# A change to a kernel

A Trainium2 kernel in raw Bass. Each change is traced through the code before it is run; then its result is given, and at the end why.

## The inputs

The reference program's inputs, by name, type and shape:

~~~text
x: float32 [6250, 256]
src: int32 [200000]
dst: int32 [200000]
edge_attr_128: float32 [200000, 128]
node_vec1: float32 [6250, 1]
node_vec1_n2: float32 [6250, 1]
L0_gnn_z_in: float32 [512, 256]
L0_gnn_z_out: float32 [512, 256]
L0_gnn_W_cent: float32 [1, 256]
L0_gnn_b_cent: float32 [256]
L0_gnn_W_vor: float32 [1, 256]
L0_gnn_b_vor: float32 [256]
L0_gnn_W_sum: float32 [128, 256]
L0_gnn_b_sum: float32 [256]
L0_ffn_router_w: float32 [8, 256]
L0_ffn_w1: float32 [8, 256, 256]
L0_ffn_b1: float32 [8, 256]
L0_ffn_w2: float32 [8, 256, 256]
L0_ffn_b2: float32 [8, 256]
L1_gnn_Wq: float32 [256, 256]
L1_gnn_bq: float32 [256]
L1_gnn_Wk: float32 [256, 256]
L1_gnn_bk: float32 [256]
L1_gnn_Wv: float32 [256, 256]
L1_gnn_bv: float32 [256]
L1_gnn_Wo: float32 [256, 256]
L1_gnn_bo: float32 [256]
L1_ffn_Wr: float32 [256, 8]
L1_ffn_br: float32 [8]
L1_ffn_W1: float32 [8, 256, 512]
L1_ffn_b1: float32 [8, 512]
L1_ffn_W2: float32 [8, 512, 256]
L1_ffn_b2: float32 [8, 256]
L1_ffn_gamma: float32 [256]
L1_ffn_beta: float32 [256]
~~~

## The kernel

This version passes the check below. Parts that the changes do not touch are left out, as marked.

~~~python
from contextlib import ExitStack
import concourse.bass as bass
from concourse import mybir
F32 = mybir.dt.float32
BF16 = mybir.dt.bfloat16
I32 = mybir.dt.int32
U32 = mybir.dt.uint32
ALU = mybir.AluOpType
ACT = mybir.ActivationFunctionType
AX = mybir.AxisListType
P = 128
N = 6250
E = 200000
D = 256
FE = 128
NB = -(-N // P)
LASTP = N - (NB - 1) * P
CB = 7
NC = NB // CB
CN = CB * P
HEADS = 8
HD = D // HEADS
KW = 2 * D
VW = D + HEADS
SW = D + 2 * HEADS
BIG = 1.0e30
NE = 8
DEG = 511
F2 = 512
EPS = 1e-5
LP = 125
EC = E // LP
KC = 2048
KEYS = P * KC
NODE0 = 1000
SPARE = NB * P
PADBIT = 13
DUMMY = ((SPARE + NODE0) << 18) | (1 << PADBIT)
GB = 8
NP1 = 3
EDGE_CUT = (0, 253, 760, 1600)
PART_COLS = (248, 496, 824)
PART_START = (0, 248, 744)
PART_BITS = (8, 9, 10)
PART_KEYS = (0, P << 8, (P << 8) + (P << 9))
L1 = sum(PART_COLS)
LM = max(PART_COLS)
B1 = L1 // GB
RING1 = 4
RING_OH = 10
HI = 50
# ... lines 52 to 58 stand in the diff
ROWS = P * RP
RB = 4
SB = RB * S
B2 = RP // RB
RINGQ = 2
RINGS = 4
PAIR = 2
B2G = -(-B2 // PAIR)
RINGK = 4
BEHIND = 2
AHEAD = 6
STROWS = ROWS + P + 1
QROWS = ROWS + NB * P
PADS = 3
class Steps:
    def __init__(self, eng, sem):
        self.eng, self.sem, self.n = eng, sem, 0
    def add(self, ins):
        ins.then_inc(self.sem, 1)
        self.n += 1
    def wait(self):
        self.eng.wait_ge(self.sem, self.n)
    def then(self, ins):
        self.add(ins)
        self.wait()
    def enter(self, i, per):
        self.start, self.base = self.n, i * per
        self.per = per
class Mem:
    pass
def allocate(nc, ctx):
    m = Mem()
    def sb(name, shape, dt=F32):
        return ctx.enter_context(nc.sbuf_tensor(name, shape, dt))
    m.sem = lambda name: ctx.enter_context(nc.semaphore(name))
    m.sort_sems = [m.sem(name) for name in ("sort_steps", "sort_turned", "sort_halves")]
    m.gathered = [m.sem(f"rows_gathered{r}") for r in range(2 * RING1)]
    m.bank = [ctx.enter_context(nc.psum_tensor(f"bank{k}", [P, 512], F32)) for k in range(8)]
    m.iota = sb("iota", [P, P])
    m.pidx = sb("pidx", [P, 1])
    m.ident = sb("ident", [P, P])
# ... lines 100 to 106 stand in the diff
    m.lastpos = sb("lastpos", [P, NP1, NB], I32)
    m.haspart = sb("haspart", [P, NP1, NB])
    m.lastrow = sb("lastrow", [P, NB], I32)
    m.firstrow = sb("firstrow", [P, NB], I32)
    m.zidx = sb("zidx", [P, 2, NB], I32)
    m.idx2 = sb("idx2", [P, L2], I32)
    m.padneg = sb("padneg", [P, L2])
    m.goes = sb("goes", [P, RP])
    m.reset = sb("reset", [P, RP])
    m.last2 = sb("last2", [P, 3])
    m.q0idx = sb("q0idx", [P, 1], I32)
    m.big = sb("big", [P, 47552])
    return m
def cut(region, at, *dims, dt=None):
    size = 1
    for d in dims:
        size *= d
    words = size // 2 if dt == BF16 else size
    v = region[:, at:at + words]
    assert at + words <= region.shape[1], (at, words, region.shape)
    if dt is not None:
        v = v.bitcast(dt)
    names = "abcd"[:len(dims)]
    if len(dims) > 1:
        v = v.rearrange(f"p ({' '.join(names)}) -> p {' '.join(names)}", **{n: d for n, d in zip(names, dims)})
    return v, at + words
class SortPlan:
    def __init__(self, bufs, bits, places, before=None):
        self.bits, self.width = bits, 1 << bits
        self.base, self.turn0, self.half0 = (before.done, before.turn_done, before.half_done) if before else (0, 0, 0)
        self.bufs = [x[:, 0:self.width] for x in bufs]
        self.places = places
        self.bw = min(512, self.width // 2)
        self.banks = self.width // self.bw
        self.in_rows = bits * (bits + 1) // 2
        self.final = 1 + self.in_rows + sum(2 + bits + j for j in range(7))
        self.done = self.base + self.final
# ... lines 144 to 155 left out
def sort_vector(dve, v, plan, flip, half, s_step, s_turn, s_half, copies):
# ... lines 157 to 167 left out
    def step(d, mirrored):
        dve.wait_ge(s_step, plan.base + n)
# ... lines 170 to 191 left out
    for j in range(7):
        dve.wait_ge(s_step, plan.base + n)
# ... lines 194 to 198 left out
        to = plan.buf(n + 1)
# ... lines 200 to 218 left out
        to = plan.buf(n + 1)
# ... lines 220 to 240 left out
def sort_tensor_steps(pe, m, plan, s_step, s_turn):
    bank, per = plan.places, plan.bw // P
    for j in range(7):
        yield plan.flipped(j)
        x = plan.buf(plan.flipped(j))
        pe.wait_ge(s_step, plan.base + plan.flipped(j))
# ... lines 247 to 252 left out
        pe.wait_ge(s_step, plan.base + plan.turned(j))
# ... lines 254 to 269 left out
def layout_first(m):
    z = Mem()
    at = 0
    z.x, at = cut(m.big, at, KC)
    z.y, at = cut(m.big, at, KC)
    z.half, at = cut(m.big, at, 1024)
    z.src, at = cut(m.big, at, EC, dt=I32)
    z.dst, at = cut(m.big, at, EC, dt=I32)
    z.eid, at = cut(m.big, at, EC, dt=I32)
    z.t1, at = cut(m.big, at, LM + 1, dt=I32)
    z.idx1, at = cut(m.big, at, L1, dt=I32)
    z.goes1, at = cut(m.big, at, L1)
    z.last1, at = cut(m.big, at, NP1, 3)
    z.prev1, at = cut(m.big, at, 1, dt=I32)
    z.pint, at = cut(m.big, at, 1, dt=I32)
    z.bits, at = cut(m.big, at, 8, dt=I32)
    z.rows, at = cut(m.big, at, RING1, GB, FE)
    z.zeros, at = cut(m.big, at, 1024)
    z.iota_jt, at = cut(m.big, at, P, GB, dt=BF16)
    z.zb, at = cut(m.big, at, P, dt=BF16)
    z.nlo, at = cut(m.big, at, EC, dt=BF16)
    z.nhi, at = cut(m.big, at, EC, dt=BF16)
    z.onehots = []
    for r in range(RING_OH - 2):
        q, at = onehot_layout(m, at)
# ... lines 295 to 299 left out
    z.saved, at = cut(m.big, at, NP1 - 1, FE)
    z.hist, at = cut(m.big, at, NP1 + 1, P)
    z.cum, at = cut(m.big, at, NP1 + 1, P)
    z.nrow, at = cut(m.big, at, P)
    z.nrow_i, at = cut(m.big, at, P, dt=I32)
    z.ends, at = cut(m.big, at, NP1 + 1)
    z.offs, at = cut(m.big, at, NP1 + 1)
    z.table, at = cut(m.big, at, NP1 + 1, P, dt=I32)
    z.trash, at = cut(m.big, at, 2, P, dt=I32)
    z.node, at = cut(m.big, at, NB)
    z.turned, at = cut(m.big, at, 2 * NP1 + 3, 64)
    z.tmp, at = cut(m.big, at, 2, NB)
    z.padk, at = cut(m.big, at, NB, dt=I32)
    z.t2, at = cut(m.big, at, L2 + 1, dt=I32)
    z.prev2, at = cut(m.big, at, 1, dt=I32)
    z.rown, at = cut(m.big, at, RP)
    z.rowi, at = cut(m.big, at, RP, dt=I32)
    z.tails = []
    for _part in range(NP1):
        q, at = tail_layout(m, at, FE)
        z.tails.append(q)
# ... lines 321 to 324 left out
    q.lo, at = cut(m.big, at, P, GB, dt=BF16)
    q.hi, at = cut(m.big, at, HI, GB, dt=BF16)
# ... lines 327 to 335 left out
    at, n = PART_START[part], PART_COLS[part]
# ... lines 337 to 341 left out
    st.add(v.tensor_scalar(z.last1[:, part, 0:2], keys[:, n - 1:n + 1], float(-NODE0), None, ALU.add))
    st.then(v.tensor_scalar(z.last1[:, part, 2:3], z.prev1, float(-NODE0), None, ALU.add))
def store_keys(q, t, plan, part, s_keys):
    keys = t["keys1"][PART_KEYS[part]:PART_KEYS[part] + (P << PART_BITS[part])]
    q.dma_start(keys.rearrange("(p k) -> p k", p=P), plan.buf(plan.final).bitcast(I32)).then_inc(s_keys, 16)
def load_places(q, t, z, part, s_loaded):
    at, n = PART_KEYS[part], PART_COLS[part]
    q.dma_start(z.t1[:, 0:n + 1], bass.AP(tensor=t["keys1"].tensor, offset=at, ap=[[n, P], [1, n + 1]])).then_inc(s_loaded, 16)
    q.dma_start(z.prev1[1:P, :], bass.AP(tensor=t["keys1"].tensor, offset=at + n - 1, ap=[[n, P - 1], [1, 1]]),
                allow_slow_non_contiguous=True).then_inc(s_loaded, 16)
def sort_plans(z, bank):
    plans = []
    for bits in PART_BITS:
        plans.append(SortPlan((z.x, z.y), bits, bank[0:2], plans[-1] if plans else None))
    return plans, SortPlan((z.x, z.y), 11, bank[0:2] + bank[4:6], plans[-1])
def sort_edges_by_source(nc, m, t, w, z, f):
    sem = m.sem
    (plan, *_later), _all = sort_plans(z, m.bank)
    s_pc, s_cst = sem("const_steps"), sem("consts_ready")
    s_set, s_in, s_in2, s_dve = sem("index_tiles_set"), sem("sources_loaded"), sem("destinations_loaded"), sem("key_steps")
    s_step, s_turn, s_half = m.sort_sems
    s_keys, s_t1 = sem("keys1_stored"), sem("keys1_loaded")
    with nc.Block() as block:
        @block.gpsimd
        def _(pool):
            st = Steps(pool, s_pc)
            st.add(pool.iota(z.eid, [[1, EC]], base=0, channel_multiplier=EC))
            st.add(pool.iota(z.pint, [[0, 1]], base=0, channel_multiplier=1))
            st.add(pool.memset(m.ident[:, :], 0.0))
            st.add(pool.memset(m.ones[:, :], 1.0))
            st.wait()
            pool.affine_select(out=m.ident[:, :], in_=m.ident[:, :], compare_op=ALU.not_equal, fill=1.0,
                               base=0, pattern=[[-1, P]], channel_multiplier=1).then_inc(s_cst, 1)
            st.add(pool.affine_select(out=m.above[:, :], in_=m.ones[:, :], compare_op=ALU.is_gt, fill=0.0,
# ... lines 376 to 382 stand in the diff
            st.add(pool.iota(z.node, [[P, NB]], base=0, channel_multiplier=1, allow_small_or_imprecise_dtypes=True))
# ... lines 384 to 390 stand in the diff
                st.add(pool.tensor_copy(z.iota_jt[:, :, k], m.iota[:, :]))
            st.wait()
        @block.sync
        def _(sp):
            sp.wait_ge(s_set, 1)
            sp.dma_start(z.src[0:LP, :], w["src"].rearrange("(p k) -> p k", p=LP)).then_inc(s_in, 16)
            sp.wait_ge(s_set, 2)
            sp.dma_start(z.dst[0:LP, :], w["dst"].rearrange("(p k) -> p k", p=LP)).then_inc(s_in2, 16)
            sp.wait_ge(s_step, plan.done)
            store_keys(sp, t, plan, 0, s_keys)
            sp.wait_ge(s_keys, 16)
            load_places(sp, t, z, 0, s_t1)
            sp.wait_ge(s_in2, 16)
        @block.vector
        def _(dve):
            v = nc.vector
            st = Steps(dve, s_dve)
            v.memset(z.src, -1).then_inc(s_set, 1)
            v.memset(z.dst, -1).then_inc(s_set, 1)
            st.add(v.memset(z.prev1, 0))
            st.add(v.memset(plan.buf(0).bitcast(I32), DUMMY))
            dve.wait_ge(s_pc, 2)
            for j in range(8):
                st.add(v.tensor_scalar(z.bits[:, j:j + 1], z.pint, j, 1, ALU.logical_shift_right, ALU.bitwise_and))
            st.wait()
            st.then(v.tensor_copy(m.flip[:, :], z.bits))
            st.then(v.tensor_scalar(m.flip[:, :], m.flip[:, :], -2.0, 1.0, ALU.mult, ALU.add))
            st.then(v.tensor_copy(z.half[:, 0:8], m.flip[:, :]))
            st.add(v.tensor_tensor(m.flip[:, 0:7], z.half[:, 0:7], z.half[:, 1:8], ALU.mult))
            st.add(v.tensor_copy(m.flip[:, 7:8], z.half[:, 0:1]))
            dve.wait_ge(s_in, 16)
            make_keys(v, st, z, 0)
            for _cost in sort_vector(dve, v, plan, m.flip, z.half, s_step, s_turn, s_half, False):
# ... lines 424 to 437 left out
    q.cont, at = cut(m.big, at, 1)
    q.same, at = cut(m.big, at, 1)
    q.rep, at = cut(m.big, at, 1)
    q.look, at = cut(m.big, at, 1, dt=I32)
    q.row_i, at = cut(m.big, at, 1, dt=I32)
    q.row_f, at = cut(m.big, at, 1)
    q.to, at = cut(m.big, at, 1)
    q.to_i, at = cut(m.big, at, 1, dt=I32)
    q.eq, at = cut(m.big, at, P)
    q.main, at = cut(m.big, at, width)
    return q, at
def tail_groups(dve, v, st, q, last, bank, s_need, s_turned, s_look, done=0):
# ... lines 450 to 453 left out
    st.then(v.scalar_tensor_tensor(out=q.rep, in0=q.same, scalar=0.5, in1=q.cont, op0=ALU.is_lt, op1=ALU.mult))
# ... lines 455 to 458 left out
def tail_places(dve, v, st, q, trash):
    st.then(v.tensor_copy(q.row_f, q.row_i))
    st.then(v.tensor_scalar(q.row_f, q.row_f, trash, None, ALU.subtract))
    st.then(v.tensor_tensor(q.row_f, q.row_f, q.rep, ALU.mult))
    st.then(v.tensor_tensor(q.to, q.row_f, trash, ALU.add))
    st.then(v.tensor_copy(q.to_i, q.to))
def attribute_sums(nc, block, m, t, w, z, f):
# ... lines 466 to 472 left out
    s_tab, s_tabst = sem("tables_ready"), sem("tables_stored")
    s_step, s_turn, s_half = m.sort_sems
    s_key, s_keys, s_t2 = sem("keys2_ready"), sem("keys2_stored"), sem("keys2_loaded")
    s_zero, s_trash = sem("query_rows_zeroed"), sem("spare_rows_zeroed")
    s_copied = sem("sums_copied")
    s_lkey, s_lkeys, s_lt1, s_late = sem("late_keys_ready"), sem("late_keys_stored"), sem("late_keys_loaded"), sem("late_places_ready")
    s_need, s_turned, s_look = sem("tail_nodes_ready"), sem("tail_nodes_turned"), sem("tail_look_ready")
    s_found, s_eq, s_prod = sem("tail_rows_found"), sem("tail_groups_ready"), sem("tail_products")
    s_main, s_fix, s_fixed = sem("tail_rows_loaded"), sem("tail_rows_ready"), sem("tail_rows_stored")
    f.sums_fixed, f.queries_zeroed = s_fixed, s_zero
    HB, GH = EC // GB, GB // 2
    @block.gpsimd
    def _(pool):
        for b in range(B1):
            r = b % RING1
            if b * GB in PART_START[1:]:
                pool.wait_ge(s_late, PART_START.index(b * GB))
            if b >= RING1:
                pool.wait_ge(s_st[r], 16 * (b // RING1))
                pool.wait_ge(s_scan, GB * (b - RING1 + 1))
            for k in range(GB):
                c = b * GB + k
                pool.indirect_dma_start(out=z.rows[:, r, k, :], out_offset=None, in_=w["edge_attr_128"][:, :],
                                        in_offset=bass.IndirectOffsetOnAxis(ap=z.idx1[:, c:c + 1], axis=0)
                                        ).then_inc(s_g[r], 16)
        pool.wait_ge(s_tabst, 32 * (NP1 + 1))
        for h, q in enumerate(z.tails):
            pool.wait_ge(s_look, h + 1)
            pool.indirect_dma_start(out=q.row_i, out_offset=None, in_=t["lastpos"][h][:, :],
                                    in_offset=bass.IndirectOffsetOnAxis(ap=q.look, axis=0)).then_inc(s_found, 16)
        pool.wait_ge(s_key, 1)
        gather_degrees(pool, m, w, f, 0, range(0, 4))
        pool.wait_ge(s_found, 16 * NP1)
        for r in range(RING1):
            pool.wait_ge(s_st[r], 16 * (B1 // RING1))
        pool.wait_ge(s_trash, 32)
# ... lines 509 to 524 stand in the diff
            sp.wait_ge(s_lkey, h)
            store_keys(sp, t, later[h - 1], h, s_lkeys)
            sp.wait_ge(s_lkeys, 16 * h)
            load_places(sp, t, z, h, s_lt1)
# ... lines 529 to 535 stand in the diff
        sp.dma_start(z.t2, bass.AP(tensor=t["keys2"].tensor, offset=0, ap=[[L2, P], [1, L2 + 1]])).then_inc(s_t2, 16)
        sp.dma_start(z.prev2[1:P, :], bass.AP(tensor=t["keys2"].tensor, offset=L2 - 1, ap=[[L2, P - 1], [1, 1]]),
                     allow_slow_non_contiguous=True).then_inc(s_t2, 16)
        sp.wait_ge(s_tabst, 32 * (NP1 + 1))
        sp.wait_ge(s_trash, 32)
    def count(dve, v, u):
        k, b = u // HB, u % HB
        r, col = u % RING_OH, slice(b * GB, (b + 1) * GB)
        if u >= RING_OH:
            dve.wait_ge(s_ohfree, u - RING_OH + 1)
        v.tensor_tensor(z.onehots[r].lo, z.iota_jt, z.nlo[:, col].unsqueeze(1).to_broadcast([P, P, GB]), ALU.is_equal)
        v.tensor_tensor(z.onehots[r].hi, z.iota_jt[:, 0:HI, :], z.nhi[:, col].unsqueeze(1).to_broadcast([P, HI, GB]),
                        ALU.is_equal).then_inc(s_oh, 1)
    def shadow(dve, v, st):
        def codes(index):
            for lo in range(0, EC, 800):
                part = slice(lo, lo + 800)
                st.then(v.tensor_scalar(z.t1[:, 0:800], index[:, part], 127, None, ALU.bitwise_and))
                st.then(v.tensor_copy(z.nlo[:, part], z.t1[:, 0:800]))
                yield 1.5
                st.then(v.tensor_scalar(z.t1[:, 0:800], index[:, part], 7, None, ALU.arith_shift_right))
                st.then(v.tensor_copy(z.nhi[:, part], z.t1[:, 0:800]))
                yield 1.5
        yield from codes(z.src)
        counted = 0
        for h in range(1, NP1):
            late = later[h - 1]
            if h > 1:
                dve.wait_ge(s_lkeys, 16 * (h - 1))
            st.then(v.memset(late.buf(0).bitcast(I32), DUMMY))
            make_keys(v, st, z, h)
            yield 4.0
            for n, cost in enumerate(sort_vector(dve, v, late, m.flip, z.half, s_step, s_turn, s_half, True)):
                yield cost
# ... lines 570 to 599 left out
        for k in range(NP1):
            st.add(v.tensor_tensor_scan(z.cum[0:64, k], z.hist[0:64, k], z.zeros[0:64, 0:P], 0.0, ALU.add, ALU.add))
# ... lines 602 to 604 left out
        st.then(v.tensor_tensor_scan(z.cum[0:64, NP1], z.nrow[0:64, :], z.zeros[0:64, 0:P], 0.0, ALU.add, ALU.add))
# ... lines 606 to 613 left out
        st.then(v.tensor_scalar(z.table[0:64], z.cum[0:64], -1.0, 0.0, ALU.add, ALU.max))
        for k in range(1, NP1):
            ins = v.tensor_scalar(z.table[0:64, k], z.table[0:64, k], float(P * PART_START[k]), None, ALU.add)
# ... lines 617 to 636 left out
        st.add(v.scalar_tensor_tensor(out=pad, in0=rows, scalar=float(S), in1=deg, op0=ALU.mult, op1=ALU.subtract))
        st.then(v.tensor_tensor(cumr, cumr, rows, ALU.subtract))
        yield 2.5
        st.then(v.scalar_tensor_tensor(out=gap, in0=z.node, scalar=float(ROWS), in1=cumr, op0=ALU.add, op1=ALU.subtract))
        st.then(v.scalar_tensor_tensor(out=rows, in0=rows, scalar=0.5, in1=gap, op0=ALU.is_lt, op1=ALU.mult))
        st.then(v.tensor_tensor(m.firstrow[:, :], cumr, rows, ALU.add))
        st.then(v.tensor_scalar(gap, z.node, float(-SPARE), None, ALU.add))
# ... lines 644 to 654 left out
        for k in range(PADS):
            st.then(v.scalar_tensor_tensor(out=cum, in0=pad, scalar=float(k) + 0.5, in1=gap, op0=ALU.is_gt, op1=ALU.mult))
            st.then(v.tensor_scalar(z.padk, cum, float(SPARE + NODE0), None, ALU.add))
# ... lines 658 to 660 left out
        for n, cost in enumerate(sort_vector(dve, v, plan, m.flip, z.half, s_step, s_turn, s_half, True)):
# ... lines 662 to 675 left out
        st.add(v.tensor_scalar(m.q0idx[:, :], z.rown[:, 0:1], float(-NODE0), float(SPARE - 1), ALU.add, ALU.min))
# ... lines 677 to 686 left out
        for h, q in enumerate(z.tails):
# ... lines 688 to 691 left out
    def _(dve):
        v = nc.vector
        scan, st = Steps(dve, s_scan), Steps(dve, s_dve)
        work = shadow(dve, v, st)
        spent = 0.0
        def sum_of(k):
            return bank[2 + k // GH][:, (k % GH) * FE:(k % GH + 1) * FE]
        def spend(until, spent):
            while spent < until:
                cost = next(work, None)
                if cost is None:
                    return until
                if cost == TURN:
                    return spent
                spent += cost
            return spent
        spent = spend(8.0, spent)
        for b in range(B1):
            r = b % RING1
            dve.wait_ge(s_g[r], 16 * GB * (b // RING1 + 1))
            for k in range(GB):
                c = b * GB + k
                if b and k % GH == 0:
                    dve.wait_ge(s_copied, 2 * (b - 1) + k // GH + 1)
                own = sum_of(k)
                if c in PART_START[1:]:
                    st.then(v.tensor_copy(z.saved[:, PART_START.index(c) - 1], sum_of(GB - 1)))
                if c in PART_START:
                    scan.then(v.tensor_copy(own, z.rows[:, r, k, :]))
                    continue
                scan.then(v.scalar_tensor_tensor(out=own, in0=sum_of((k - 1) % GB), scalar=z.goes1[:, c:c + 1],
                                                 in1=z.rows[:, r, k, :], op0=ALU.mult, op1=ALU.add))
            spent = spend(8.0 + 7.95 * (b + 1), spent)
# ... lines 725 to 732 stand in the diff
            v.tensor_tensor(q.main, q.main, bank[7][:, h * P:(h + 1) * P], ALU.add).then_inc(s_fix, 1)
    @block.tensor
    def _(pe):
        pe.matmul(bank[4][:, :P], lhsT=z.zb, rhs=z.zb, start=True, stop=True, skip_group_check=True)
        pe.matmul(bank[4][:, P:2 * P], lhsT=z.zb, rhs=z.zb, start=True, stop=True, skip_group_check=True)
        pe.matmul(bank[5][:, :P], lhsT=z.zb, rhs=z.zb, start=True, stop=True, skip_group_check=True)
        def add_counts(first, until):
            for u in range(first, until):
                r, k = u % RING_OH, u // HB
                pe.wait_ge(s_oh, u + 1)
                for j in range(GB):
                    part = sum(u * GB + j >= cut for cut in EDGE_CUT[1:NP1]) if k == 0 else 0
                    mm = pe.matmul(bank[4 + k][:, part * 64:part * 64 + HI], lhsT=z.onehots[r].lo[:, :, j],
                                   rhs=z.onehots[r].hi[:, :, j], start=False, stop=True, skip_group_check=True)
                mm.then_inc(s_ohfree, 1)
            return until
        counted = 0
        for h in range(1, NP1):
            more = 0
            for _turn in sort_tensor_steps(pe, m, later[h - 1], s_step, s_turn):
                counted = add_counts(counted, counted + more)
                more = COUNTS_PER_TURN[h - 1]
            counted = add_counts(counted, counted + more)
        add_counts(counted, 2 * HB)
        pe.wait_ge(s_ohfree, 2 * HB)
        pe.transpose(bank[7][:, 0:64], m.ones[0:64, :], m.ident[0:64, 0:64]).then_inc(s_hist, 1)
        pe.wait_ge(s_pre, 1)
        for k in range(NP1):
            tr = pe.transpose(bank[6][0:64, (1 + k) * P:(2 + k) * P], z.turned[:, k], m.ident[:, :])
        tr.then_inc(s_offs, 1)
        pe.wait_ge(s_pre, 2)
        pe.matmul(bank[6][0:64, 0:NP1 + 1], lhsT=m.above[0:64, 0:64], rhs=z.ends[0:64, :], start=True, stop=True,
                  skip_group_check=True).then_inc(s_offs, 1)
        pe.wait_ge(s_pre, 3)
        for k, x in enumerate((*(z.cum[0:64, i] for i in range(NP1 + 1)), z.nrow[0:64, :])):
# ... lines 768 to 770 left out
        for h, q in enumerate(z.tails):
# ... lines 772 to 776 left out
        for h, q in enumerate(z.tails):
# ... lines 778 to 780 left out
    def _(act):
        into = [t["sums"][P * at:P * (at + n), :].rearrange("(p k) f -> p k f", p=P) for at, n in zip(PART_START, PART_COLS)]
        qz = t["qrow"][0:ROWS, :].rearrange("(p k) d -> p (k d)", p=P)
        for b in range(B1):
# ... lines 785 to 793 left out
            if b < B2:
                act.dma_start(qz[:, b * 1024:(b + 1) * 1024], z.zeros).then_inc(s_zero, 16)
        act.wait_ge(s_zero, 16 * B2)
def gather_degrees(pool, m, w, f, c, which):
    for i in which:
        k, b = i // CB, i % CB
        table, z = ((w["L0_gnn_z_in"], f.zin), (w["L0_gnn_z_out"], f.zout))[k]
        pool.indirect_dma_start(out=z[:, b, :], out_offset=None, in_=table[:, :],
                                in_offset=bass.IndirectOffsetOnAxis(ap=m.zidx[:, k, c * CB + b:c * CB + b + 1], axis=0)
                                ).then_inc(f.degrees, 16)
def put(dma, sem, amount=16):
    dma.then_inc(sem, amount)
def row_norm(dve, act_sem, back_sem, st, v, m, x, out, stats, mv, rstd, want_act, want_back):
# ... lines 807 to 809 left out
    st.add(v.tensor_copy(rstd[:, 0, 0:1], stats[:, 0, 0:1]))
    for b in range(CB):
        ins = v.bn_aggr(mv[:, b, :], stats[:, b, :])
    ins.then_inc(act_sem, 1)
    dve.wait_ge(back_sem, want_back)
    st.then(v.reciprocal(rstd[:, 1, :], rstd[:, 0, :]))
    for b in range(CB):
        st.add(v.tensor_scalar(out[:, b, :], x[:, b, :], mv[:, b, 0:1], rstd[:, 1, b:b + 1], ALU.subtract, ALU.mult))
# ... lines 818 to 826 left out
    at = m.big.shape[1] - NODE_WORDS
    f.w1, at = cut(m.big, at, 2, NE, D)
    f.w2, at = cut(m.big, at, 2, NE, D)
    f.wqkv, at = cut(m.big, at, 2, 3, D)
    f.wsum, at = cut(m.big, at, D)
    f.b1, at = cut(m.big, at, 2 * NE)
    f.router, at = cut(m.big, at, 2, NE)
    f.rowc, at = cut(m.big, at, 6, D)
    f.bkv, at = cut(m.big, at, 2 * D)
    f.nodes, at = cut(m.big, at, 2, NB)
    f.x0, at = cut(m.big, at, CB, D)
# ... lines 838 to 845 left out
def load_node_inputs(act, f, w):
# ... lines 847 to 855 left out
        (f.rowc[:, 1], w["L0_gnn_b_cent"].unsqueeze(0).to_broadcast([P, D])),
        (f.rowc[:, 2], w["L0_gnn_W_vor"].to_broadcast([P, D])),
        (f.rowc[:, 3], w["L0_gnn_b_vor"].unsqueeze(0).to_broadcast([P, D])),
        (f.rowc[:, 4], w["L0_gnn_b_sum"].unsqueeze(0).to_broadcast([P, D])),
        (f.rowc[:, 5], w["L1_gnn_bq"].unsqueeze(0).to_broadcast([P, D])),
        (f.bkv[:, 0:D], w["L1_gnn_bk"].unsqueeze(0).to_broadcast([P, D])),
        (f.bkv[:, D:2 * D], w["L1_gnn_bv"].unsqueeze(0).to_broadcast([P, D])),
    ]
    for dst, src in loads:
        put(act.dma_start(dst, src), f.loaded)
    for e in range(NE):
        put(act.dma_start(f.b1[:, 2 * e:2 * e + 2], w["L0_ffn_b1"][e, :].rearrange("(k p) -> p k", p=P),
                          allow_slow_non_contiguous=True), f.loaded)
    for k in range(2):
        put(act.dma_start(f.router[:, k, :], w["L0_ffn_router_w"][:, k * P:(k + 1) * P].rearrange("e p -> p e"),
                          allow_slow_non_contiguous=True), f.loaded)
    for k, name in enumerate(("node_vec1_n2", "node_vec1")):
        put(act.dma_start(f.nodes[:, k, 0:NB - 1], w[name][0:(NB - 1) * P, :].rearrange("(b p) o -> p (b o)", p=P),
                          allow_slow_non_contiguous=True), f.loaded)
        put(act.dma_start(f.nodes[0:LASTP, k, NB - 1:NB], w[name][(NB - 1) * P:N, :]), f.loaded)
    put(act.dma_start(f.x0, w["x"][0:CN, :].rearrange("(b p) d -> p b d", p=P)), f.s_x[0])
def node_stage(nc, block, m, t, w, f):
    sem = m.sem
    w1, w2, wqkv, wsum, b1, router = f.w1, f.w2, f.wqkv, f.wsum, f.b1, f.router
    rowc, bkv, nodes = f.rowc, f.bkv, f.nodes
    late_x, at = cut(m.big, 0, 2, CB, D)
    xs = [f.x0, late_x[:, 0], late_x[:, 1]]
    tok, at = cut(m.big, at, CB, D)
    tokb, at = cut(m.big, at, CB, D)
    assert at == 4 * CB * D
    zin, zout, at = f.zin, f.zout, at + 2 * CB * D
    sg, at = cut(m.big, at, NP1, CB, FE)
    sgT, at = cut(m.big, at, CN)
    kvo, at = cut(m.big, at, CB, KW)
    qo, at = cut(m.big, at, CB, D)
    emb, at = cut(m.big, at, CB, D)
    tT, at = cut(m.big, at, 2, 2, CN)
    tTb, at = cut(m.big, at, 2, CN)
    hT, at = cut(m.big, at, 2, 2, CN)
    b2, at = cut(m.big, at, NE, D)
    bo, at = cut(m.big, at, D)
    bn, at = cut(m.big, at, 3, CB, 6)
    mv, at = cut(m.big, at, 3, CB, 2)
    rstd, at = cut(m.big, at, 3, 2, CB)
    lg, at = cut(m.big, at, CB, NE)
    top, at = cut(m.big, at, CB, NE)
    topi, at = cut(m.big, at, CB, NE, dt=U32)
    topf, at = cut(m.big, at, CB, NE)
    wts, at = cut(m.big, at, 3, CB)
    comb, at = cut(m.big, at, 2, CB, NE)
    comb2, at = cut(m.big, at, CB, NE)
    eps, at = cut(m.big, at, 2)
    assert at <= m.big.shape[1] - NODE_WORDS
    SCALE = float(HD) ** -0.5
    names = ("node_setup_steps", "node_steps", "affine_ready", "sigmoids_ready",
             "sums_masked", "tokens_ready", "late_tokens_ready", "gap_ready", "gap_exp", "combine_ready", "x1_ready", "bias_rows_loaded", "x2_ready",
             "kv_ready", "kv_stored", "q_scattered",
             "banks_for_scalar_filled", "banks_for_scalar_read", "banks_for_vector_filled", "banks_for_vector_read")
    s = {n: sem(n) for n in names}
    s_x = f.s_x
    s_x2 = [sem(f"x2_stored{r}") for r in range(3)]
    s_stats = [sem(f"norm_stats{k}") for k in range(3)]
    s_dev = [sem(f"norm_deviation{k}") for k in range(3)]
    s_af, s_ar = s["banks_for_scalar_filled"], s["banks_for_scalar_read"]
    s_vf, s_vr = s["banks_for_vector_filled"], s["banks_for_vector_read"]
    LOADS = 16 * (4 + 12 + NE + 2 + 4)
    RA = RV = 4
    ALL = NP1 * CB
    LAST_PIECES = ((0, 3), (3, 6), (6, CB))
    f.stored, f.all_stored = s["kv_stored"], 32 * (NC - 1 + len(LAST_PIECES))
    f.projected = s["kv_ready"]
    f.scattered, f.all_scattered = s["q_scattered"], NC * CB * 16
    f.kept, f.all_kept = s_x2, [16 * len(range(r, NC, 3)) for r in range(3)]
    def pairs(j):
        return range(2 * j, min(2 * j + 2, CB))
    def reads(c, e):
        n = 5
        for chunk in range(c + 1):
            sums = 2 if chunk else 3
            for expert in range(e + 1 if chunk == c else NE):
                if chunk + 1 < NC:
                    n += 4 * (expert == sums) + (expert == 6)
                if chunk:
                    n += 2 * (expert >= 2) + 2 * (expert == 3)
                n += 4
        return n
    @block.sync
    def _(sp):
# ... lines 944 to 954 left out
        sp.wait_ge(f.sums_fixed, 16 * NP1)
# ... lines 956 to 962 left out
            put(sp.dma_start(t["x2"][c * CN:(c + 1) * CN, :].rearrange("(b p) d -> p b d", p=P), xs[c % 3]), s_x2[c % 3])
            if c + 3 < NC:
                load_x(c + 3)
            for lo, hi in LAST_PIECES if c == NC - 1 else ((0, CB),):
                if c == NC - 1:
                    sp.wait_ge(s_vr, reads(c, NE - 1) + 2 * hi)
                else:
                    sp.wait_ge(s["kv_ready"], c + 1)
                at = slice(c * CN + lo * P, c * CN + hi * P)
                put(sp.dma_start(t["kv"][at, :].rearrange("(b p) d -> p b d", p=P), kvo[:, lo:hi]), s["kv_stored"])
                put(sp.dma_start(t["qlin"][at, :].rearrange("(b p) d -> p b d", p=P), qo[:, lo:hi]), s["kv_stored"])
        sp.wait_ge(s["kv_stored"], f.all_stored)
        sp.wait_ge(s["kv_ready"], NC)
        for r in range(3):
            sp.wait_ge(s_x2[r], 16 * len(range(r, NC, 3)))
    @block.gpsimd
    def _(pool):
        def gather(c, first, end):
            for i in range(first, end):
                h, b = i // CB, i % CB
                col = slice(c * CB + b, c * CB + b + 1)
                pool.indirect_dma_start(out=sg[:, h, b, :], out_offset=None, in_=t["sums"][:, :],
                                        in_offset=bass.IndirectOffsetOnAxis(ap=m.lastpos[:, h, col], axis=0)
                                        ).then_inc(f.rows, 16)
        def scatter(c):
            if c < NC - 1:
                pool.wait_ge(s["kv_ready"], c + 1)
            for b in range(CB):
                if c == NC - 1:
                    pool.wait_ge(s_vr, reads(c, NE - 1) + 2 * b + 1)
                col = slice(c * CB + b, c * CB + b + 1)
                pool.indirect_dma_start(out=t["qrow"][:, :], out_offset=bass.IndirectOffsetOnAxis(
                    ap=m.firstrow[:, col], axis=0), in_=qo[:, b, :], in_offset=None).then_inc(s["q_scattered"], 16)
# ... lines 996 to 1001 stand in the diff
        gather(1, 12, ALL)
        for c in range(NC):
            if c >= 2:
                scatter(c - 2)
            if c + 1 < NC:
                if c:
                    pool.wait_ge(s["x1_ready"], c)
                for e, first, end in ((0, 0, CB), (1, CB, 2 * CB)):
                    pool.wait_ge(s_vr, reads(c, e) - 2)
                    gather_degrees(pool, m, w, f, c + 1, range(first, end))
            if c + 2 < NC:
                for e, first, end in ((3, 0, 4), (4, 4, 8), (5, 8, 12), (6, 12, 16), (7, 16, ALL)):
                    pool.wait_ge(s_vr, reads(c, e) - 4)
                    gather(c + 2, first, end)
        scatter(NC - 2)
        scatter(NC - 1)
        pool.wait_ge(s["q_scattered"], NC * CB * 16)
# ... lines 1019 to 1025 stand in the diff
        st = Steps(dve, s["node_steps"])
        ring = Banks(m.bank[4:8])
        def filled():
            bank = ring.next()
            dve.wait_ge(s_vf, ring.n)
            return bank
        def stats(k, x):
            for b in range(CB):
                st.add(v.bn_stats(bn[:, k, b, :], x[:, b, :]))
            st.wait()
            for b in range(CB):
                ins = v.bn_aggr(mv[:, k, b, :], bn[:, k, b, :])
            ins.then_inc(s_stats[k], 1)
        def normalize(k, c, x, out, done):
            dve.wait_ge(s_dev[k], c + 1)
            st.then(v.reciprocal(rstd[:, k, 1, :], rstd[:, k, 0, :]))
            for b in range(CB):
                ins = v.tensor_scalar(out[:, b, :], x[:, b, :], mv[:, k, b, 0:1], rstd[:, k, 1, b:b + 1], ALU.subtract, ALU.mult)
                if b < CB - 1:
                    st.add(ins)
            ins.then_inc(done[0], 1)
            st.wait()
            dve.wait_ge(done[0], done[1])
        def x_of(c):
            return xs[c % 3]
        def first_stats(c):
            dve.wait_ge(s_x[c % 3], 16 * (c // 3 + 1) + (16 if c == NC - 1 else 0))
            stats(0, x_of(c))
        def mask_sums(c):
            dve.wait_ge(f.rows, (c + 1) * NP1 * CB * 16)
            for h in range(NP1):
                st.add(v.tensor_tensor(sg[:, h], sg[:, h], m.haspart[:, h, c * CB:(c + 1) * CB].unsqueeze(2).to_broadcast([P, CB, FE]),
                                       ALU.mult))
            st.wait()
# ... lines 1060 to 1078 left out
        def add_terms(c):
            x = x_of(c)
            dve.wait_ge(f.degrees, (c + 1) * 2 * CB * 16)
            for b in range(CB):
                st.add(v.scalar_tensor_tensor(out=x[:, b, :], in0=rowc[:, 4], scalar=m.outdeg[:, c * CB + b:c * CB + b + 1],
                                              in1=x[:, b, :], op0=ALU.mult, op1=ALU.add))
            st.wait()
            st.then(v.tensor_tensor(x, x, zin, ALU.add))
            if c == 0:
                st.then(v.tensor_tensor(x, x, zout, ALU.add))
            else:
                v.tensor_tensor(x, x, zout, ALU.add).then_inc(s["x1_ready"], 1)
                dve.wait_ge(s["x1_ready"], c)
# ... lines 1092 to 1113 left out
        def combine(c):
# ... lines 1115 to 1119 left out
            st.add(v.tensor_tensor(own, m.iota[:, None, 0:NE].to_broadcast([P, CB, NE]),
                                   topf[:, :, 0:1].to_broadcast([P, CB, NE]), ALU.is_equal))
            st.then(v.tensor_tensor(comb2, m.iota[:, None, 0:NE].to_broadcast([P, CB, NE]),
# ... lines 1123 to 1133 left out
                for b in pairs(j):
                    ins = v.scalar_tensor_tensor(out=x[:, b, :], in0=bank[:, (b % 2) * D:(b % 2 + 1) * D],
                                                 scalar=comb[:, c % 2, b, e:e + 1], in1=x[:, b, :], op0=ALU.mult, op1=ALU.add)
                ins.then_inc(s_vr, 1)
        def add_bias(c, e):
            x = x_of(c)
            if c == 0 and e == 0:
                dve.wait_ge(s["bias_rows_loaded"], 32)
            dve.wait_ge(s_vr, ring.n)
            for b in range(CB):
                st.add(v.scalar_tensor_tensor(out=x[:, b, :], in0=b2[:, e], scalar=comb[:, c % 2, b, e:e + 1],
                                              in1=x[:, b, :], op0=ALU.mult, op1=ALU.add))
        def last_stats(c):
            dve.wait_ge(s_vr, ring.n)
            stats(2, x_of(c))
        def last_norm(c):
            normalize(2, c, x_of(c), tokb, (s["late_tokens_ready"], c + 1))
            v.tensor_tensor(x_of(c), x_of(c), bo.unsqueeze(1).to_broadcast([P, CB, D]), ALU.add).then_inc(s["x2_ready"], 1)
        def project(c, b):
            if b == 0 and c:
                dve.wait_ge(s["kv_stored"], c * 32)
                dve.wait_ge(s["q_scattered"], c * CB * 16)
            bank = filled()
            v.scalar_tensor_tensor(out=qo[:, b, :], in0=bank[:, 0:D], scalar=SCALE, in1=rowc[:, 5],
                                   op0=ALU.mult, op1=ALU.add).then_inc(s_vr, 1)
            bank = filled()
            v.tensor_tensor(kvo[:, b, :], bank[:, 0:KW], bkv[:, 0:KW], ALU.add).then_inc(s_vr, 1)
            if b == CB - 1:
                dve.wait_ge(s_vr, ring.n)
                st.then(v.tensor_copy(bn[:, 2, 0, 0:1], mv[:, 2, 0, 0:1]))
                v.tensor_copy(bn[:, 2, 0, 1:2], mv[:, 2, 0, 0:1]).then_inc(s["kv_ready"], 1)
        first_stats(0)
        dve.wait_ge(f.loaded, LOADS)
# ... lines 1167 to 1175 stand in the diff
        choose(0)
        combine(0)
        for c in range(NC):
            before, after = c > 0, c + 1 < NC
            if before:
                last_stats(c - 1)
            if after:
                first_stats(c + 1)
            add_expert(c, 0)
            if before and after:
                mask_sums(c + 1)
            if before:
                last_norm(c - 1)
            if after:
                first_norm(c + 1)
            add_expert(c, 1)
            if c == 0:
                mask_sums(c + 1)
            if after:
                affine(c + 1)
            if before and after:
                add_projected(c + 1)
            if before:
                project(c - 1, 0)
            add_expert(c, 2)
            if c == 0:
                add_projected(c + 1)
            if before and after:
                add_terms(c + 1)
            if before:
                project(c - 1, 1)
                project(c - 1, 2)
            add_expert(c, 3)
            if c == 0:
                add_terms(c + 1)
# ... lines 1211 to 1236 left out
    def _(pe):
# ... lines 1238 to 1320 left out
        for c in range(NC):
# ... lines 1322 to 1327 left out
            if before and after:
                sums = turn_sums(c + 1)
            expert(c, 1, ready)
            ready, coming = coming, hidden(c, 3)
            if c == 0:
                sums = turn_sums(c + 1)
            if before:
                late = turn_late(c - 1, (2, 3))
            if before and after:
                project_sums(sums)
# ... lines 1338 to 1342 left out
            if c == 0:
                project_sums(sums)
# ... lines 1345 to 1375 left out
    def _(act):
# ... lines 1377 to 1382 left out
        def deviation(k, c):
            act.wait_ge(s_stats[k], c + 1)
            a(rstd[:, k, 0, :], mv[:, k, :, 1], ACT.Sqrt, bias=eps[:, 0:1]).then_inc(s_dev[k], 1)
# ... lines 1386 to 1448 left out
def attention(nc, block, m, t, f):
    sem, bank = m.sem, m.bank
    kv, at = cut(m.big, 0, RINGK, SB, KW)
    qr, at = cut(m.big, at, RINGQ * PAIR, RB, D)
    state, at = cut(m.big, at, RINGS, RB, SW)
    peak, at = cut(m.big, at, 2, HEADS, RB + 1)
    fresh, at = cut(m.big, at, HEADS, RB + 1)
    settled, at = cut(m.big, at, 2, HEADS, RB + 1)
    breaks, at = cut(m.big, at, B2, HEADS, RB + 1, dt=BF16)
    links, at = cut(m.big, at, B2, HEADS, RB + 1, dt=BF16)
    score, at = cut(m.big, at, 2, SB, HEADS)
    drop, at = cut(m.big, at, 2, HEADS)
    keep, at = cut(m.big, at, 2, HEADS, RB + 1)
    added, at = cut(m.big, at, HEADS, RB + 1)
    running, at = cut(m.big, at, HEADS, RB + 1)
    tmp, at = cut(m.big, at, VW)
    q0, at = cut(m.big, at, D)
    eqT, at = cut(m.big, at, P)
    contb, at = cut(m.big, at, P)
    gmax, at = cut(m.big, at, HEADS)
    dtail, at = cut(m.big, at, 2, HEADS)
    wtail, at = cut(m.big, at, 2, HEADS)
    q, at = tail_layout(m, at, SW)
# ... lines 1472 to 1484 left out
    s_main, s_fix, s_fixed = sem("tail2_rows_loaded"), sem("tail2_rows_ready"), sem("tail2_rows_stored")
    f.states_fixed = s_fixed
# ... lines 1487 to 1502 left out
    def _(pool):
# ... lines 1504 to 1527 left out
        pool.wait_ge(s_fix, 1)
        pool.indirect_dma_start(out=t["st"][:, :], out_offset=bass.IndirectOffsetOnAxis(ap=q.to_i, axis=0),
                                in_=q.main, in_offset=None).then_inc(s_fixed, 16)
        pool.wait_ge(s_fixed, 16)
# ... lines 1532 to 1562 left out
    def _(dve):
        v = nc.vector
        st = Steps(dve, s_dve)
# ... lines 1566 to 1692 left out
        tail_places(dve, v, st, q, m.trash2[:, :])
# ... lines 1694 to 1714 left out
        v.tensor_tensor(own, own, bank[4][:, 0:VW], ALU.add).then_inc(s_fix, 1)
# ... lines 1716 to 1779 left out
def output_stage(nc, block, m, t, w, f, out):
    sem, bank = m.sem, m.bank
    x3, at = cut(m.big, 0, NC, CB, D)
    tT_all, at = cut(m.big, at, NC, 2, CN)
    rows, at = cut(m.big, at, 2, CB, SW)
    att, at = cut(m.big, at, 2, CB, D)
    aT, at = cut(m.big, at, 2, CN)
    tok, at = cut(m.big, at, CB, D)
    wo, at = cut(m.big, at, 2, D)
    bn, at = cut(m.big, at, CB, 6)
    mv, at = cut(m.big, at, NC, CB, 2)
    rstd, at = cut(m.big, at, NC, CB)
    dev, at = cut(m.big, at, CB)
    shift, at = cut(m.big, at, CB)
    late_mv, at = cut(m.big, at, CB, 2)
    late_rstd, at = cut(m.big, at, 2, CB)
    den, at = cut(m.big, at, CB, HEADS)
    eps, at = cut(m.big, at, 2)
    sums, at = cut(m.big, at, 2, 2 * NC)
    msum, at = cut(m.big, at, 2)
    wr, at = cut(m.big, at, 2, NE)
    br, at = cut(m.big, at, NE)
    rt, at = cut(m.big, at, 12, NE)
    rti, at = cut(m.big, at, NE, dt=U32)
    w1, at = cut(m.big, at, 2, 2, F2)
    w2, at = cut(m.big, at, 2, 4, D)
    b1, at = cut(m.big, at, 2, 4)
    b2, at = cut(m.big, at, 2, D)
    gamma, at = cut(m.big, at, D)
    beta, at = cut(m.big, at, D)
    share, at = cut(m.big, at, 2)
    b2s, at = cut(m.big, at, D)
    wrow, at = cut(m.big, at, 2, P)
# ... lines 1813 to 1866 left out
    def _(dve):
        v = nc.vector
        st = Steps(dve, s["o_steps"])
        dve.wait_ge(f.states_fixed, 16)
        st.add(v.memset(eps, EPS))
# ... lines 1872 to 1897 left out
        def stats(c):
            for b in range(CB):
                st.add(v.bn_stats(bn[:, b, :], x3[:, c, b, :]))
            st.wait()
            for b in range(CB):
                ins = v.bn_aggr(mv[:, c, b, :], bn[:, b, :])
            ins.then_inc(s["o_norm_stats"], 1)
        def norm_factors(c):
# ... lines 1906 to 1908 left out
            st.then(v.reciprocal(rstd[:, c, :], dev))
            v.scalar_tensor_tensor(out=shift, in0=mv[:, c, :, 0], scalar=-1.0, in1=rstd[:, c, :], op0=ALU.mult,
# ... lines 1911 to 1923 left out
        r.then(v.tensor_reduce(msum, sums, AX.X, ALU.add))
# ... lines 1925 to 1953 left out
    def _(act):
# ... lines 1955 to 1964 left out
        def copy_tokens(c):
            for k in range(2):
                for i, (lo, hi) in enumerate(quads):
# ... lines 1968 to 1971 left out
                    a(tT_all[:, c, k, lo * P:lo * P + n], bk[:, 0:n], ACT.Copy,
                      accum_out=sums[:, k, 2 * c + i:2 * c + i + 1]).then_inc(s_ar, 1)
        def deviation(c):
            act.wait_ge(s["o_norm_stats"], c + 1)
            a(dev, mv[:, c, :, 1], ACT.Sqrt, bias=eps[:, 0:1]).then_inc(s["o_norm_deviation"], 1)
        def norm(c):
            act.wait_ge(s["o_norm_factors"], c + 1)
            for b in range(CB):
                ins = a(tok[:, b, :], x3[:, c, b, :], ACT.Identity, scale=rstd[:, c, b:b + 1], bias=shift[:, b:b + 1])
# ... lines 1981 to 2040 left out
    def _(sp):
# ... lines 2042 to 2044 left out
        for u, (c, lo, hi) in enumerate(units):
# ... lines 2046 to 2052 left out
    def _(dve):
# ... lines 2054 to 2067 left out
        st = Steps(dve, s["f_steps"])
        def unit(u, c, lo, hi):
            n, own = hi - lo, slice(lo, hi)
            xc, tk, nm = x3[:, c, own], tok[:, own], normed[:, own]
            for b in range(lo, hi):
                st.add(v.tensor_scalar(tok[:, b, :], x3[:, c, b, :], mv[:, c, b, 0:1], rstd[:, c, b:b + 1], ALU.subtract, ALU.mult))
# ... lines 2074 to 2085 left out
            for b in range(lo, hi):
                st.add(v.bn_stats(bn[:, b, :], tok[:, b, :]))
            st.wait()
            for b in range(lo, hi):
                ins = v.bn_aggr(late_mv[:, b, :], bn[:, b, :])
# ... lines 2091 to 2102 left out
        for u, (c, lo, hi) in enumerate(units):
            unit(u, c, lo, hi)
    @block.scalar
    def _(act):
        a = nc.scalar.activation
        def late_deviation(u):
            c, lo, hi = units[u]
            act.wait_ge(s["f_norm_stats"], u + 1)
            a(late_rstd[:, 0, lo:hi], late_mv[:, lo:hi, 1], ACT.Sqrt, bias=eps[:, 0:1]).then_inc(s["f_norm_deviation"], 1)
        act.wait_ge(s["first_expert_weights"], 32)
        for u, (c, lo, hi) in enumerate(units):
            for ef in range(8):
# ... lines 2115 to 2121 left out
                for h, cols in enumerate(columns(lo, hi)):
# ... lines 2123 to 2127 left out
    def _(pe):
        def hidden(u, ef):
# ... lines 2130 to 2133 left out
            for h, cols in enumerate(columns(lo, hi)):
# ... lines 2135 to 2138 left out
        def products(u, ef):
            c, lo, hi = units[u]
            pe.wait_ge(s["f_gelu"], u * 8 + ef + 1)
            for i, b in enumerate(range(lo, hi)):
# ... lines 2143 to 2169 left out
def build_program(nc, w, out):
    def dram(name, shape, dt=F32):
        return nc.dram_tensor(name, shape, dt, kind="Internal").ap()
    t = {
        "keys1": dram("keys_by_source", [sum(P << bits for bits in PART_BITS)], I32),
        "keys2": dram("keys_by_source_and_destination", [KEYS], I32),
        "sums": dram("running_sums", [SUMROWS, FE]),
        "lastpos": [dram(f"last_place_of_node{h}", [SPARE + P, 1], I32) for h in range(NP1)],
        "lastrow": dram("last_row_of_node", [SPARE + P, 1], I32),
# ... lines 2179 to 2212 left out
~~~

## The check

Each version is built for the chip and then run in the instruction-level simulator with its race detector on. The run must end, and the outputs must be finite and agree with the reference within bounds. A version can fail by a data race, a semaphore race, a deadlock, NaN or inf, wrong values, a read of memory that it has not written, or a refusal by the build. The simulator fills memory that was never written with NaN and refuses most reads of bytes that still belong to an earlier tile.

## Change 1, to the kernel above

~~~diff
--- before.py
+++ after.py
@@ -52,7 +52,7 @@
 COUNTS_PER_TURN = (5, 11)
 TURN = -1.0
 PLACES = P * L1
-SUMROWS = PLACES + P + 1
+SUMROWS = PLACES + NP1 * (P + 1) + 1
 S = 4
 L2 = 1712
 RP = L2 // S
@@ -100,7 +100,7 @@
     m.above = sb("above", [P, P])
     m.ones = sb("ones", [P, P])
     m.flip = sb("flip", [P, 8])
-    m.trash1 = sb("trash1", [P, 1])
+    m.trash1 = sb("trash1", [P, NP1])
     m.trash2 = sb("trash2", [P, 1])
     m.outdeg = sb("outdeg", [P, NB])
     m.has = sb("has", [P, NB])
@@ -376,7 +376,7 @@
                                       base=0, pattern=[[1, P]], channel_multiplier=-1))
             st.add(pool.iota(m.iota[:, :], [[1, P]], base=0, channel_multiplier=0, allow_small_or_imprecise_dtypes=True))
             st.add(pool.iota(m.pidx[:, :], [[0, 1]], base=0, channel_multiplier=1, allow_small_or_imprecise_dtypes=True))
-            st.add(pool.iota(m.trash1[:, :], [[0, 1]], base=PLACES, channel_multiplier=1,
+            st.add(pool.iota(m.trash1[:, :], [[P, NP1]], base=PLACES, channel_multiplier=1,
                              allow_small_or_imprecise_dtypes=True))
             st.add(pool.iota(m.trash2[:, :], [[0, 1]], base=ROWS, channel_multiplier=1,
                              allow_small_or_imprecise_dtypes=True))
@@ -384,7 +384,7 @@
             st.add(pool.memset(z.zeros, 0.0))
             st.add(pool.memset(z.zb, 0.0))
             st.add(pool.memset(f.nodes, 0.0))
-            st.add(pool.memset(z.trash[:, 0, :], PLACES + P))
+            st.add(pool.iota(z.trash[:, 0, :], [[0, P]], base=PLACES + NP1 * P, channel_multiplier=1))
             st.add(pool.memset(z.trash[:, 1, :], ROWS + P))
             st.wait()
             for k in range(GB):
@@ -509,16 +509,16 @@
         for q in z.tails:
             pool.indirect_dma_start(out=q.main, out_offset=None, in_=t["sums"][:, :],
                                     in_offset=bass.IndirectOffsetOnAxis(ap=q.row_i, axis=0)).then_inc(s_main, 16)
-        gather_degrees(pool, m, w, f, 0, range(4, 8))
-        pool.wait_ge(s_fix, NP1)
+        gather_degrees(pool, m, w, f, 0, range(4, 6))
         for h, q in enumerate(z.tails):
+            pool.wait_ge(s_fix, h + 1)
             pool.indirect_dma_start(out=t["sums"][:, :], out_offset=bass.IndirectOffsetOnAxis(ap=q.to_i, axis=0),
                                     in_=q.main, in_offset=None).then_inc(s_fixed, 16)
-            gather_degrees(pool, m, w, f, 0, range(8 + 2 * h, 10 + 2 * h))
-            pool.wait_ge(s_fixed, 16 * (h + 1))
+        gather_degrees(pool, m, w, f, 0, range(6, 8))
+        pool.wait_ge(s_fixed, 16 * NP1)
     @block.sync
     def _(sp):
-        sp.dma_start(t["sums"][PLACES:SUMROWS, :].rearrange("(p k) f -> p (k f)", p=43), z.zeros[0:43, 0:3 * FE]).then_inc(s_trash, 16)
+        sp.dma_start(t["sums"][PLACES:SUMROWS, :].rearrange("(p k) f -> p (k f)", p=97), z.zeros[0:97, 0:4 * FE]).then_inc(s_trash, 16)
         sp.dma_start(t["st"][ROWS:STROWS, :].rearrange("(p k) f -> p (k f)", p=43), z.zeros[0:43, 0:3 * SW]).then_inc(s_trash, 16)
         load_node_inputs(sp, f, w)
         for h in range(1, NP1):
@@ -529,7 +529,7 @@
         sp.wait_ge(s_tab, 1)
         for k, table in enumerate((*t["lastpos"], t["lastrow"])):
             sp.dma_start(table[0:SPARE, :].rearrange("(b p) o -> b (p o)", p=P), z.table[0:NB, k]).then_inc(s_tabst, 16)
-            sp.dma_start(table[SPARE:SPARE + P, :].rearrange("(b p) o -> b (p o)", p=P), z.trash[0:1, k // NP1]).then_inc(s_tabst, 16)
+            sp.dma_start(table[SPARE:SPARE + P, :].rearrange("(b p) o -> b (p o)", p=P), z.trash[k % NP1:k % NP1 + 1, k // NP1]).then_inc(s_tabst, 16)
         sp.wait_ge(s_key, 1)
         sp.dma_start(t["keys2"].rearrange("(p k) -> p k", p=P), plan.buf(plan.final).bitcast(I32)).then_inc(s_keys, 16)
         sp.wait_ge(s_keys, 16)
@@ -725,8 +725,8 @@
         for _cost in work:
             pass
         dve.wait_ge(s_found, 16 * NP1)
-        for q in z.tails:
-            tail_places(dve, v, st, q, m.trash1[:, :])
+        for h, q in enumerate(z.tails):
+            tail_places(dve, v, st, q, m.trash1[:, h:h + 1])
         dve.wait_ge(s_prod, 1)
         dve.wait_ge(s_main, 16 * NP1)
         for h, q in enumerate(z.tails):
@@ -996,6 +996,7 @@
         pool.wait_ge(f.sums_fixed, 16 * NP1)
         pool.wait_ge(f.queries_zeroed, 16 * B2)
         gather(0, 0, ALL)
+        gather_degrees(pool, m, w, f, 0, range(8, 2 * CB))
         pool.wait_ge(s_vr, reads(0, 0) - 4)
         gather(1, 0, 12)
         pool.wait_ge(s_vr, reads(0, 0) - 2)
@@ -1019,7 +1020,6 @@
     @block.vector
     def _(dve):
         v = nc.vector
-        dve.wait_ge(f.sums_fixed, 16 * NP1)
         dve.wait_ge(f.queries_zeroed, 16 * B2)
         pre = Steps(dve, s["node_setup_steps"])
         pre.then(v.memset(eps, EPS))
@@ -1167,9 +1167,9 @@
         pre.then(v.tensor_scalar(rowc[:, 5], rowc[:, 5], SCALE, None, ALU.mult))
         first_norm(0)
         affine(0)
-        add_terms(0)
         add_sigmoids(0)
         mask_sums(0)
+        add_terms(0)
         add_projected(0)
         second_stats(0)
         second_norm(0)
~~~

### Trace

1. The hunks, in order.
   - `SUMROWS` grows from PLACES+129 to PLACES+388.
   - `m.trash1` goes from [P,1] to [P,3].
   - The `m.trash1` iota becomes PLACES+128h+p.
   - `z.trash[:, 0, :]` becomes an iota, PLACES+384+partition.
   - The pool tail drops the waits between scatters, waits on `s_fix` per scatter, and re-slices the degree gathers as 4:6 and 6:8.
   - The DMA zeroing the spare rows of `sums` uses 97 partitions of 4 rows.
   - The trash source for table k is partition k%3.
   - `tail_places` gets a column of `trash1` per part.
   - The pool of the node stage gathers degrees 8:14 after `gather(0, 0, ALL)`.
   - The vector stream of the node stage loses `dve.wait_ge(f.sums_fixed, 16 * NP1)`.
   - `add_terms(0)` moves behind `mask_sums(0)`.

2. Sizes. L1 = 248+496+824 = 1568, so PLACES = 200704. The spare region has 3·129+1 = 388 = 97·4 rows. The source `z.zeros[0:97, 0:512]` lies inside a 1024-wide tile. Scatter trash rows are PLACES+0..383 and lookup trash rows are PLACES+384..386, so the largest index is below PLACES+388. All values are under 2^24 and so exact in fp32. No out-of-bounds access arises here.

3. Table trash. k=0,1,2 give `z.trash[k:k+1, 0]` = PLACES+384+k; k=3 gives `z.trash[0:1, 1]` = ROWS+P, as before. The iota sits in the same `st.add` chain as the memset it replaces, followed by `st.wait()`. The operand is an int32 SBUF tile on GpSimd, like `z.eid`. This closes.

4. Can the three overlapping scatters hit the same DRAM row? A non-representative row goes to PLACES+128h+p, which is disjoint across h. A real row of part h lies at or above `P * PART_START[h]` within its own part. A representative whose lookup is spare goes to PLACES+384+h, also distinct. The row sets are disjoint across parts, so the removed waits are not needed for DRAM order.

5. Are the scatter inputs ready? The vector stream runs every `tail_places` with `st.then`, then `dve.wait_ge(s_main, 16 * NP1)`, and only then increments `s_fix` to 1, 2, 3. Scatter h waits for h+1, so `q.main` and `q.to_i` are written and all three gathers from `sums` have landed. `s_fixed` is shared by three DMAs in flight, but every printed wait on it asks for the full 48. There is no partial-count ambiguity.

6. Degrees. The counts are 4+2+2+6 = 14, or 224 increments, and `add_terms(0)` waits for 224. Chunk 1's degree gathers wait for `s_vr` at reads(0,0)-2 = 9-2 = 7. The base of 5 belongs to the chunk 0 preamble, so 7 comes after `add_terms(0)` in vector order. Moving `add_terms(0)` behind `mask_sums(0)` keeps it before `add_projected(0)`. `gather(0)` precedes the new degree gathers on pool and waits on nothing of theirs, so no cycle forms.

7. The removed vector wait. Question: what does the vector engine write before anything else orders it after the scatters? The scatters read `q.main` and `q.to_i` from `m.big`, which the node stage reuses. The addresses in words of `layout_first` are: x, y, half to 5120; src, dst, eid to 9920; t1 10745; idx1 12313; goes1 13881; last1, prev1, pint, bits 13900; rows 17996; zeros 19020; iota_jt 19532; zb 19596; nlo, nhi 21196; eight onehots of 712 to 26892. Lines 295-299 are left out; call their shift d. Then saved 27148, hist 27660, cum 28172, nrow and nrow_i 28428, ends and offs 28436, table 28948, trash 29204, node 29253, turned 29829, tmp 29927, padk 29976, t2 31689, prev2 31690, rown and rowi 32546. Each tail takes 8 small words, 128 for eq and 128 for main, 264 in all. Thus main of tail 0 is [32682, 32810)+d, tail 1 [32946, 33074)+d, tail 2 [33210, 33338)+d.

8. The node layout: late_x 3584, tok 5376, tokb 7168, zin and zout 10752, sg 13440, sgT 14336, kvo 17920, qo 19712, emb 21504, tT 25088, tTb 26880, hT 30464, b2 32512, bo 32768, bn 32894, mv 32936, rstd 32978, lg to topf 33202, wts 33223, comb and comb2 33391, eps 33393. With d = 0, `bn[:, 0]` is [32768, 32810), the last 42 columns of tail 0's main.

9. Could d remove the overlap? The printed `f` tiles take 4096+4096+1536+256+16+16+1536+512+98+1792 = 13954 words at the top, starting no later than 33598. They are loaded by `load_node_inputs` while the tails live, so d is at most 260. For d under 128, bn of norm 0 meets main 0. For d from 85 to 225, `mv[:, 0]` at [32894, 32908) meets main 0. For d from 215, bn of norm 0 reaches `to_i` of tail 0 at 32553+d. Every shift that fits leaves a collision; a negative one has no printed support.

10. Does another wait order these writes? After its last `s_fix` increment the vector stream does `dve.wait_ge(f.queries_zeroed, 16 * B2)`, `memset(eps)`, then `first_stats(0)`, which waits only for `s_x[0]` at 16. The query zeroing is queued by the scalar engine during the scan loop. `s_x[0]` comes from `load_node_inputs`, before the tails. Neither follows `s_fixed`. `st.add(v.bn_stats(bn[:, k, b, :], x[:, b, :]))` therefore writes while the scatter of tail 0 may still be reading. The Trainium skill's DMA page says data has moved only once the full completion count arrives, with about 2 µs fixed cost. The first vector wait tied to the fix is `f.rows` in `mask_sums(0)`, after stats and norm.

11. Further exposure: `rstd[:, 0, 1, :]` at [32943, 32950) meets main 1 at d = 0, written by `reciprocal` in `first_norm(0)`. The scalar engine's `deviation` follows `s_stats[0]`, which no longer implies the scatters are done.

12. Weighing: trash rows, counts and degree order hold. The missing wait leaves vector writes to bn, mv and rstd unordered with the scatters' SBUF reads, on every schedule as far as the semaphores go. A race detector should report it before wrong sums reach a comparison. The forecast is a data race.

Verdict before the run: it fails with a data race (chance of passing: 5 in 100).

### Result

The version failed with a data race.

~~~text
RaceCondition: Single-core race (core 0)
WRITE(big) without proper synchronization with prior op READ(big) that updates tail_rows_stored to 16, but this WRITE only waited on tail_rows_stored >= 0. The prior op is SDMA packets on SWDGE queue 0 (qPoolDynamic) engines 0,1,2,3,4,5,6,7,8,9,10,11,12,13,14,15 (#1580 on engine 0).
Prior Instruction I-5779 :  PL DMACopy out=[dt.float32@running_sums_set:[[128, 201092], [1, 128]]] in=[dt.float32@big_set+32682:[[47552, 128], [1, 128]], dt.int32@big_set+32553:[[47552, 128], [1, 1]], R[Pool_last_index_5777]] queue=qPoolDynamic mode=Copy oob_is_err=True cce_op=AluOpType.bypass single_packet=False ant_dge_precooked=False  update:S[tail_rows_stored]+=16
Current Instruction I-19420 : DVE BNStats wait:S[x_loaded0]>=16 out=[dt.float32@big_set+32768:[[47552, 128], [1, 6]]] in=[dt.float32@big_set+45760:[[47552, 128], [1, 256]]]  update:S[node_steps]++1
~~~

## Trying a fix

Steps 7 to 10 found this fault. The scatter reads `q.main` at `big_set+32682` and `to_i` at 32553, so the shift is 0; `BNStats` writes `bn` from 32768, having waited for `x_loaded0` but not for `tail_rows_stored`. The fix tried puts the removed `f.sums_fixed` wait back.

~~~diff
--- before.py
+++ after.py
@@ -1021,4 +1021,5 @@
     def _(dve):
         v = nc.vector
+        dve.wait_ge(f.sums_fixed, 16 * NP1)
         dve.wait_ge(f.queries_zeroed, 16 * B2)
         pre = Steps(dve, s["node_setup_steps"])
~~~

The count of 48 holds every node-stage vector write, and what its signals release, behind all three scatters, so `bn`, `mv` and `rstd` no longer meet their reads. No cycle forms: each scatter needs only `s_fix`, raised earlier on the vector engine. The overlapped scatters, separate trash rows and later degree gathers stay. The remaining risk is a hidden fault in the unwaited scatters into `sums` or in the moved `add_terms(0)`; the row sets and counts appear sound. Chance of passing: 88 in 100.

The patched version passed the check.

The run confirms that the restored wait suffices under the race detector; the patched version was not run on a chip. It cures the fault, and gives up one hunk: node-stage vector work no longer starts beside the scatters. "each scatter needs only `s_fix`" is too narrow: pool also passes `pool.wait_ge(s_trash, 32)` and others first. None of those waits needs the node stage's vector stream, so no cycle forms all the same. `mv`, which step 12 and the paragraph above name too, lies with shift 0 at [32894, 32936), inside `eq` of tail 1, which no scatter reads; only `bn` and `rstd` met the scatters' reads. By the printed lines the wait could also stand before `first_stats(0)`, since `eps` at 33391 meets no tail; that placement was not run, and lines that might wait for `node_setup_steps` are left out.

## Why change 1 failed

The deciding rule rests on the Trainium skill's DMA page: of a DMA's own semaphore only the full count, not a partial one, shows that the DMA is finished. A vector write to bytes that a DMA reads has to be ordered after the end of that read, and in this kernel a wait for the scatters' full count gives that order. In the original kernel the stage-entry wait on `f.sums_fixed` supplied that order for the whole vector stream of the node stage. A chip could therefore store norm statistics as sums in `running_sums`; how often was not measured.

The trace in hindsight. The forecast was right, by the real cause. Steps 7, 8 and 10 decided it.

Step 9, "For d from 215, bn of norm 0 reaches `to_i` of tail 0", holds only to 256. For 257 to 260 the collision is `rstd[:, 0]`, [32936, 32950), with main 0, so its conclusion stands. The message settles the doubt over lines 295-299: d = 0.

Step 11's second overlap, `rstd[:, 0, 1, :]` with main 1 from 32946, is not named by the message. It is real by the addresses, and the patched version orders it with the same wait.

To carry over. When a stage-entry wait is deleted in a kernel that reuses one SBUF region, compute the addresses of every access that now runs before the next wait tied to the outstanding DMAs, on that engine or on one that its signals release. Compare the writes with the bytes those DMAs still read or write, index columns included, and the reads with the bytes they still write.
